# A change to a kernel

A Trainium2 kernel in raw Bass for eight cores. Each change is traced through the code before it is run; then its result is given, and at the end why.

## The inputs

The reference program's inputs, by name, type and shape, before any split over the cores:

~~~text
x: float32 [2, 1024, 256]
cond_1024: float32 [2, 256]
L0_cond_W: float32 [512, 512]
L0_cond_W_b: float32 [512]
L0_cond_U: float32 [512, 256]
L0_cond_U_b: float32 [256]
L0_attn_Wq: float32 [1024, 128]
L0_attn_Wk: float32 [256, 128]
L0_attn_Wv: float32 [256, 128]
L0_attn_Wo: float32 [256, 1024]
L0_attn_q_phase_angle: float32 [16]
L0_attn_alibi_log_slopes: float32 [16]
L0_cond2_W1: float32 [256, 256]
L0_cond2_b1: float32 [256]
L0_cond2_W2: float32 [256, 256]
L0_cond2_b2: float32 [256]
L0_ffn_Wg: float32 [8, 256]
L0_ffn_bg: float32 [8]
L0_ffn_W1: float32 [8, 64, 256]
L0_ffn_W2: float32 [8, 256, 64]
~~~

## The kernel

This version passes the check below. Parts that the changes do not touch are left out, as marked.

~~~python
from contextlib import ExitStack
import concourse.bass as bass
import numpy as np
from concourse import mybir
F32 = mybir.dt.float32
F16 = mybir.dt.float16
U32 = mybir.dt.uint32
I32 = mybir.dt.int32
ACT = mybir.ActivationFunctionType
ALU = mybir.AluOpType
AX = mybir.AxisListType
P = 128
# ... lines 13 to 27 left out
HEADS, GROUPS, HD = 16, 4, 64
REP = HEADS // GROUPS
INNER = HEADS * HD
IC = INNER // P
NB = T // P
KEY_CHUNKS = P // STEPS
QW = P // STRIPES
HALF_T = T // 2
SCORE_SCALE = HD ** -0.5
POS_SCALE = 16.0
PEAK_SCALE = 32.0
MASKED, MASK_STEP = -60000.0, 32.0
RING = 4
LAG = 3
ROUND = 1.5 * 2.0 ** 23
TURN = (6.28125, 0.0019340515136718750, 2 * np.pi - 6.28125 - 0.0019340515136718750)
PI_BELOW = 3.1415925
EXPERTS, RANK = 8, 64
ER = EXPERTS * RANK
MT = ER // P
QB = ROWS // P
FFN_SCALE = 2.0
# ... lines 50 to 55 stand in the diff
            return ctx.enter_context(nc.sbuf_tensor(name, shape, dt))
        kept = Kept()
        kept.ident = sb("ident", [P, P])
        kept.ident16 = sb("ident16", [P, P], F16)
        kept.big_ident, kept.ident_by_key = sb("big_ident", [P, P], F16), sb("ident_by_key", [P, P], F16)
        kept.hist_hi, kept.hist_lo = (sb(name, [P, KT, NB, STEPS, KEY_CHUNKS], F16) for name in ("hist_hi", "hist_lo"))
        kept.stripe_is = sb("stripe_is", [P, STRIPES])
        kept.x_rows = sb("x_rows", [P, KT, ROWS])
        kept.wq_hi, kept.wq_lo = sb("wq_hi", [P, INNER], F16), sb("wq_lo", [P, INNER], F16)
        kept.wkv_hi, kept.wkv_lo = sb("wkv_hi", [P, 2, GROUPS * HD], F16), sb("wkv_lo", [P, 2, GROUPS * HD], F16)
        kept.woT_hi, kept.woT_lo = sb("woT_hi", [P, IC, D], F16), sb("woT_lo", [P, IC, D], F16)
        kept.w1_hi, kept.w1_lo = sb("w1_hi", [P, KT, ER], F16), sb("w1_lo", [P, KT, ER], F16)
        kept.wg_hi, kept.wg_lo = sb("wg_hi", [P, KT, EXPERTS], F16), sb("wg_lo", [P, KT, EXPERTS], F16)
        kept.w2T_hi, kept.w2T_lo = sb("w2T_hi", [P, MT, D], F16), sb("w2T_lo", [P, MT, D], F16)
        kept.bg_wide = sb("bg_wide", [P, EXPERTS])
        kept.gate = sb("gate", [P, KT])
        kept.spread = sb("spread", [64, ER], F16)
        kept.expert_no = sb("expert_no", [P, EXPERTS])
        kept.mask_q = sb("mask_q", [P, P], F16)
        kept.mask_k = sb("mask_k", [P, QW], F16)
        kept.wo_raw, kept.w1_raw, kept.w2_raw = sb("wo_raw", [P, IC, D]), sb("w1_raw", [P, KT, ER]), sb("w2_raw", [P, MT, D])
        kept.wg_raw = sb("wg_raw", [P, KT, EXPERTS])
        kept.select = sb("select", [P, STRIPES, P], F16)
        kept.q_a = sb("q_a", [P, GROUPS, NB, REP, QW], F16)
# ... lines 80 to 88 stand in the diff
    def sem(name):
        return sems.enter_context(nc.semaphore(name))
    w_hi, w_lo = sb("w_hi", [P, 2 * KT, G3], F16), sb("w_lo", [P, 2 * KT, G3], F16)
    bias = sb("bias", [P, GT])
    scaled_bias = sb("scaled_bias", [P, GT])
    h0T = sb("h0T", [P, KT])
    xp_hi, xp_lo = sb("xp_hi", [P, GT, STEPS, CHUNKS], F16), sb("xp_lo", [P, GT, STEPS, CHUNKS], F16)
    wide = [P, KT, CHUNKS]
    starts = [sb(f"start{i}", wide) for i in range(3)]
    h32 = [sb(f"h32_{i}", wide) for i in range(2)]
    rh32, rh_hi, rh_lo = sb("rh32", wide), sb("rh_hi", wide, F16), sb("rh_lo", wide, F16)
    uh32, uh_hi, uh_lo = sb("uh32", wide), sb("uh_hi", wide, F16), sb("uh_lo", wide, F16)
    t32, t_hi, t_lo = sb("t32", wide), sb("t_hi", wide, F16), sb("t_lo", wide, F16)
    r_gate = sb("r_gate", wide)
    u_gate, u_not = [sb(f"u_gate{i}", wide) for i in range(3)], [sb(f"u_not{i}", wide) for i in range(2)]
    zeros = sb("zeros", [P, CHUNKS], F16)
    path = sb("path", [P, KT, STEPS + 1, CHUNKS], F16)
    off = sb("off", wide, F16)
    off_r, off_rh, off_u, off_z, off_c = (sb(name, wide, F16) for name in ("off_r", "off_rh", "off_u", "off_z", "off_c"))
    gap, ahead_of = sb("gap", wide), sb("ahead_of", wide)
    off_sq = sb("off_sq", wide)
    decay, miss, move = sb("decay", wide), sb("miss", wide), sb("move", wide)
# ... lines 111 to 117 left out
    def early_sb(name, shape, dt=F32):
        return beginning.enter_context(nc.sbuf_tensor(name, shape, dt))
# ... lines 120 to 142 left out
    banks = [ctx.enter_context(nc.psum_tensor(f"gru_bank{i}", [P, 512], F32)) for i in range(8)]
# ... lines 144 to 146 left out
    w_in = [[sem(f"w_in{n}_{part}") for part in ("W", "U")] for n in range(2)]
    angle_in, slope_in, small_in, bias_in, h0_in, wq_in, tables_in, stripe_in, rest_in, cond_in, late_in, ident_in, keys_in = (
        sem(name) for name in ("angle_in", "slope_in", "small_in", "bias_in", "h0_in", "wq_in", "tables_in", "stripe_in", "rest_in", "cond_in", "late_in", "ident_in", "keys_in"))
# ... lines 150 to 192 left out
        return a.rearrange("p (h a) -> p h a", a=1).broadcast_to((a.shape[0], a.shape[1], n))
    def sums(bank, l):
        return bank[(l // QUAD) % 2][:, :].rearrange("p (m q j) -> p m q j", m=KT, q=QUAD)[:, :, l % QUAD, :]
    off_bank = [cand_bank, side_bank]
    def off_at(n):
        return off_bank[n % 2][:, :].rearrange("p (s k j) -> p s k j", s=4, k=KT)[:, n // 2 % 4, :, :]
    def quad(a, n):
        return a[:, :, QUAD * n:QUAD * (n + 1), :]
    def four_sums(bank, n):
        return bank[n % 2][:, :].rearrange("p (k q j) -> p k q j", k=KT, q=QUAD)
    QUADS = STEPS // QUAD
    def until_settled(engine, name, one_pass):
        engine.wait_ge(verdict[name], 1)
        engine.sem_inc(verdict[name], -1)
        more = engine.value_load(unsettled[0:1, 0:1], min_val=0, max_val=P)
        with engine.If(more > 0):
            with engine.Fori(0, 2 * CHUNKS):
                again = engine.value_load(unsettled[0:1, 0:1], min_val=0, max_val=P)
                with engine.If(again > 0):
                    one_pass()
                    engine.wait_ge(verdict[name], 1)
# ... lines 214 to 223 stand in the diff
                         ins["xT"].rearrange("(k p) t -> p k t", p=P)[:, :, HALF_T * c:HALF_T * (c + 1)]).then_inc(x_in[c], 16)
        for name, at, part_in in zip(("W", "U"), W_PARTS, w_in[1]):
            sp.dma_start(w_raw[:, KT:2 * KT, at], ins[name][KT * P:2 * KT * P, :].rearrange("(k p) n -> p k n", p=P)).then_inc(part_in, 16)
        sp.dma_start(kept.ident16[:, :], ins["ident16"]).then_inc(ident_in, 16)
        sp.dma_start(kept.ident[:, :], ins["ident"]).then_inc(ident_in, 16)
        sp.dma_start(wkv_raw[:, 0, :], ins["wkT"]).then_inc(tables_in, 16)
        sp.dma_start(wkv_raw[:, 1, :], ins["wvT"]).then_inc(tables_in, 16)
        sp.dma_start(wq_raw[:, :, :, :].rearrange("p h d x -> p (h d x)"), ins["wqT"]).then_inc(wq_in, 16)
        sp.dma_start(kept.stripe_is[:, :], ins["stripe_is"].broadcast_to((P, STRIPES))).then_inc(stripe_in, 16)
        sp.dma_start(c_bias[:, :, :].rearrange("p l k -> p (l k)"), ins["c_bias"]).then_inc(small_in, 16)
        sp.dma_start(c1T[:, :, :], ins["c1T"].rearrange("(k p) n -> p k n", p=P)).then_inc(cond_in, 16)
        sp.dma_start(c2T[:, :, :], ins["c2T"].rearrange("(k p) n -> p k n", p=P)).then_inc(cond_in, 16)
        sp.dma_start(kept.wg_raw[:, :, :], ins["wgT"].rearrange("(k p) n -> p k n", p=P)).then_inc(late_in, 16)
        sp.dma_start(kept.w1_raw[:, :, :], ins["w1T"].rearrange("(k p) n -> p k n", p=P)).then_inc(late_in, 16)
        for n in range(2):
            sp.dma_start(kept.wo_raw[:, 4 * n:4 * n + 4, :], ins["woT"][512 * n:512 * (n + 1), :].rearrange("(c p) d -> p c d", p=P)).then_inc(late_in, 16)
        sp.dma_start(kept.w2_raw[:, :, :], ins["w2T"].rearrange("(m p) d -> p m d", p=P)).then_inc(late_in, 16)
        sp.dma_start(kept.bg_wide[:, :], ins["bg"].broadcast_to((P, EXPERTS))).then_inc(rest_in, 16)
        for k in range(KT):
            sp.dma_start(kept.x_rows[:, k, :], ins["xT_rows"][P * k:P * (k + 1), :]).then_inc(rest_in, 16)
        sp.dma_start(key_rows[64:P, :], ins["key_rows"]).then_inc(keys_in, 16)
        for to, name in ((ident_in_time, "big_ident"), (mask_q_in_time, "mask_q")):
            sp.dma_start(to[:, :], ins[name]).then_inc(keys_in, 16)
        for to, name in ((kept.big_ident, "big_ident"), (kept.mask_k, "mask_k"), (kept.spread, "spread")):
            sp.dma_start(to[:, :], ins[name]).then_inc(rest_in, 16)
        sp.dma_start(kept.expert_no[:, :], ins["expert_no"].broadcast_to((P, EXPERTS))).then_inc(rest_in, 16)
        sp.wait_ge(wq_in, 16)
        sp.wait_ge(tables_in, TABLES)
        sp.wait_ge(rest_in, REST)
# ... lines 253 to 260 stand in the diff
            nonlocal done
            op.then_inc(prepared, 1)
            done += 1
            pool.wait_ge(prepared, done)
        pool.wait_ge(angle_in, 16)
        step(G.tensor_scalar(whole_turns[:, :], angle[:, :], 1 / (2 * np.pi), ROUND, ALU.mult, ALU.add))
        step(G.tensor_scalar(whole_turns[:, :], whole_turns[:, :], ROUND, None, ALU.subtract))
        for part in TURN:
            step(G.tensor_scalar(cos[:, :], whole_turns[:, :], part, None, ALU.mult))
            step(G.tensor_tensor(angle[:, :], angle[:, :], cos[:, :], ALU.subtract))
        G.tensor_scalar(angle[:, :], angle[:, :], PI_BELOW, -PI_BELOW, ALU.min, ALU.max).then_inc(angles_set, 1)
        pool.wait_ge(bias_in, 16)
        G.tensor_scalar(scaled_bias[:, :], bias[:, :], WSCALE, None, ALU.mult).then_inc(bias_set, 1)
        step(G.memset(ones[:, :], 1.0))
        def x_high(c):
            pool.wait_ge(x_in[c], 16)
            at = slice(HALF_CHUNKS * c, HALF_CHUNKS * (c + 1))
            for k in range(KT):
                G.tensor_copy(xT_hi[:, k, :, at], xT[:, k, HALF_T * c:HALF_T * (c + 1)].rearrange("p (j l) -> p l j", l=STEPS)).then_inc(x_hi_set[c], 1)
        x_high(1)
        pool.wait_ge(x_hi_set[1], KT)
        pool.wait_ge(sines_set, 1)
# ... lines 283 to 293 left out
        def rotation():
            pool.wait_ge(wq_in, 16)
            for n in range(2):
# ... lines 297 to 302 left out
                pool.sem_inc(rotated, 1)
# ... lines 304 to 333 left out
        def history():
            for q in range(STEPS):
                pool.wait_ge(hist_hi_set, q + 1)
                G.tensor_tensor(kept.hist_lo[:, :, :, q, :], in_blocks(h32[q % 2][:, :, :]), kept.hist_hi[:, :, :, q, :], ALU.subtract).then_inc(hist_lo_set, 1)
            pool.sem_inc(hist_hi_set, -STEPS)
        def history_from_path():
            pool.wait_ge(path_set, 1 + STEPS)
            pool.wait_ge(off_r_set, 1)
            step(G.memset(miss_sq[:, :, :, :], 0.0))
            for q in range(STEPS):
                last = G.tensor_copy(kept.hist_hi[:, :, :, q, :], in_blocks(path[:, :, q + 1, :]))
            step(last)
        def sizes():
            pool.wait_ge(off_start_set, 2)
            step(G.tensor_scalar(off_sq[:, :, :], rest_up[:, :, 0, :], 1 / UP, None, ALU.mult))
            step(G.tensor_tensor(miss_sq[:, 1, :, :], off_sq[:, :, :], off_sq[:, :, :], ALU.mult))
            for q in range(STEPS - 1):
                pool.wait_ge(off_kept, q + 1)
                step(G.tensor_tensor(in_blocks(off_sq[:, :, :]), kept.hist_lo[:, :, :, q, :], kept.hist_lo[:, :, :, q, :], ALU.mult))
                step(G.tensor_tensor(miss_sq[:, 1, :, :], miss_sq[:, 1, :, :], off_sq[:, :, :], ALU.add))
            pool.sem_inc(off_seen, 1)
# ... lines 355 to 362 stand in the diff
        for name, at, part_in in zip(("W", "U"), W_PARTS, w_in[0]):
            act.dma_start(w_raw[:, 0:KT, at], ins[name][0:KT * P, :].rearrange("(k p) n -> p k n", p=P)).then_inc(part_in, 16)
        act.dma_start(h0T[:, :], ins["cond"]).then_inc(h0_in, 16)
        def weights_high(n, part):
            at = W_PARTS[part]
            act.wait_ge(w_in[n][part], 16)
            for k in range(KT * n, KT * (n + 1)):
                A(w_hi[:, k, at], w_raw[:, k, at], ACT.Copy, scale=WSCALE).then_inc(w_hi_set, 1)
        def x_high(c):
            act.wait_ge(x_in[c], 16)
            at = slice(HALF_CHUNKS * c, HALF_CHUNKS * (c + 1))
            for k in range(KT):
                A(xT_hi[:, k, :, at], xT[:, k, HALF_T * c:HALF_T * (c + 1)].rearrange("p (j l) -> p l j", l=STEPS), ACT.Copy).then_inc(x_hi_set[c], 1)
        act.wait_ge(angles_set, 1)
        A(sin[:, :], angle[:, :], ACT.Sin)
        A(half_sin[:, :], angle[:, :], ACT.Sin, scale=0.5).then_inc(sines_set, 1)
        act.wait_ge(slope_in, 16)
        A(slope[64:67, :], slope[64:67, :], ACT.Exp).then_inc(slope_exp_set, 1)
        act.wait_ge(bias_set, 1)
        A(table_out[:, :], scaled_bias[:, 0:1], ACT.Sigmoid)
        weights_high(0, 0)
# ... lines 384 to 391 left out
        def preparation():
            for j, (raw, hi, _) in enumerate(early):
# ... lines 394 to 454 left out
        def one_pass(first=0, beside=None, layers=None, kept_too=False, path_too=False):
# ... lines 456 to 468 left out
                    keep(q - 1)
                if path_too and q:
                    keep_path(q - 1)
                if beside is not None:
                    next(beside, None)
                if layers and q in layers:
                    layer(*layers[q])
            if kept_too:
                keep(count - 1)
            if path_too:
                keep_path(count - 1)
            act.sem_inc(r_sum, cold - count)
            for counted_up in (u_sum, c_sum_set):
                act.sem_inc(counted_up, -count)
        work = preparation()
        one_pass(STEPS - WARM, work)
        one_pass(0, work)
        one_pass(0, work, {LAYER_AT + 5: (0, c_sig), LAYER_AT + 10: (1, kept.gate)}, path_too=True)
        evaluate()
        for _ in work:
            pass
# ... lines 490 to 497 stand in the diff
            for k in range(KT * n, KT * (n + 1)):
                dve.wait_ge(w_hi_set, 2 * KT * n + KT * part + k % KT + 1)
                V.scalar_tensor_tensor(out=w_lo[:, k, at], in0=w_raw[:, k, at], scalar=WSCALE, in1=w_hi[:, k, at],
                                       op0=ALU.mult, op1=ALU.subtract).then_inc(w_split, 1)
        def x_low(c):
            for k in range(KT):
                dve.wait_ge(x_hi_set[c], k + 1)
                at = slice(HALF_CHUNKS * c, HALF_CHUNKS * (c + 1))
                V.tensor_tensor(xT_lo[:, k, :, at], xT[:, k, HALF_T * c:HALF_T * (c + 1)].rearrange("p (j l) -> p l j", l=STEPS),
                                xT_hi[:, k, :, at], ALU.subtract).then_inc(x_split, 1)
        V.memset(zeros[:, :], 0.0)
        V.memset(kept.v_hi[:, :, :, HD:2 * HD], 1.0).then_inc(warm_set, 1)
        V.memset(kept.v_lo[:, :, :, HD:2 * HD], 0.0)
        V.memset(move[:, :, 0], 0.0)
        weights_low(0, 0)
        x_low(0)
        x_low(1)
        weights_low(0, 1)
        dve.wait_ge(h0_in, 16)
        V.tensor_copy(starts[0][:, :, 0], h0T[:, :]).then_inc(start_set, 1)
        dve.wait_ge(bias_set, 1)
# ... lines 519 to 528 left out
        def warm_up():
# ... lines 530 to 554 left out
            dve.sem_inc(c_set, -WARM)
            for counted_up in (r_set, u_set, uh32_set, t32_set, h32_set):
                dve.sem_inc(counted_up, 1 - WARM)
# ... lines 558 to 619 left out
        def compare_off():
# ... lines 621 to 631 left out
            dve.sem_inc(compared, -3)
# ... lines 633 to 672 left out
        def take_off(precise):
            for counted_up in (r_set, u_set, c_set, h32_set, uh32_set, t32_set):
                dve.sem_inc(counted_up, -STEPS)
            if precise:
                dve.sem_inc(rh32_set, -STEPS)
        ends = h32[(STEPS - 1) % 2]
        moves = 0
        def correct(was, now, last):
# ... lines 681 to 694 left out
            dve.sem_inc(decay_set, 1 - STEPS)
        def compare():
# ... lines 697 to 703 left out
            dve.sem_inc(compared, -3)
        def conclude():
            dve.wait_ge(verdict["dve"], 1)
            dve.sem_inc(verdict["dve"], -1)
            V.tensor_copy(unsettled[:, :], side_bank[0:1, 0:1]).then_inc(verdict["dve"], 1)
            dve.wait_ge(verdict["dve"], 1)
            for name in ("pe", "act", "pool"):
                dve.sem_inc(verdict[name], 1)
        def last_pass():
# ... lines 713 to 715 left out
            dve.sem_inc(hist_lo_set, -STEPS)
            take_off(True)
            conclude()
        def again():
# ... lines 720 to 723 left out
            dve.sem_inc(compared, -2)
            V.tensor_tensor(t_lo[:, :, :], starts[-1][:, :, :], t_hi[:, :, :], ALU.subtract).then_inc(t_lo_set, 1)
            dve.sem_inc(t_hi_set, 1)
            last_pass()
        warm_up()
        for i in range(2):
            steps(starts[i], False, path_too=(i == 1))
            if i == 0:
                take_off(False)
            correct(starts[i], starts[i + 1], i == 1)
        off_start(starts[-1])
        take_off(False)
        evaluate()
        moves += 2
        aim(0)
        moves += 1
        dve.wait_ge(by_set, 3 * QUADS)
        linear_pass(0)
        dve.wait_ge(moved, moves)
        correct_off()
        aim(1)
        moves += 1
        linear_pass(1)
        dve.wait_ge(moved, moves)
# ... lines 748 to 755 stand in the diff
                MM(banks[0][0:HD, 0:GROUPS * HD], kept.v_hi[:, 0, 0, HD:2 * HD], kept.v_hi[:, 0, :, HD:2 * HD], start=True, stop=True)
        pe.wait_ge(warm_set, 1)
        pe.wait_ge(x_in[0], 16)
        keep_warm(36)
        for n, (c, m) in enumerate(units):
            if n >= 8:
                pe.wait_ge(xp_split, n - 7)
            cols, at = slice(P * m, P * (m + 1)), slice(HALF_STEPS * c, HALF_STEPS * (c + 1))
            for half in x_hi_set:
                pe.wait_ge(half, KT)
            for i, (w, x) in enumerate(((w_hi, xT_hi), (w_lo, xT_hi), (w_hi, xT_lo))):
                for k in range(KT):
                    pe.wait_ge(w_split if i == 1 else w_hi_set, KT * (m >= 2 * KT) + k + 1)
                    if i == 2:
                        pe.wait_ge(x_split, 2 * KT)
                    mm = MM(banks[n % 8][:, :], w[:, k, cols], x[:, k, at, :].rearrange("p l j -> p (l j)"), start=(k == 0 and i == 0), stop=(k == KT - 1 and i == 2))
            mm.then_inc(xp_sums, 1)
        pe.wait_ge(w_hi_set, 4 * KT)
        pe.wait_ge(w_split, 4 * KT)
        pe.wait_ge(ident_in, 32)
        pe.wait_ge(xp_split, len(units))
# ... lines 777 to 782 left out
        def products(bank, l, g, of, weights, fresh=False):
# ... lines 784 to 794 left out
        def take(work, count):
            for _, _mm in zip(range(count), work):
                pass
        def one_pass(precise, inputs=(xp_hi, xp_lo), first=0, beside=iter(())):
# ... lines 799 to 842 left out
            pe.sem_inc(t_hi_set, cold - count)
            pe.sem_inc(rh_hi_set, cold - count)
            pe.sem_inc(uh_hi_set, 1 + cold - count)
            if precise:
                for counted_up in (t_lo_set, rh_lo_set):
                    pe.sem_inc(counted_up, -count)
                pe.sem_inc(uh_lo_set, 1 - count)
# ... lines 850 to 888 left out
        def linear_pass(number):
            done = STEPS * number
            pe.wait_ge(rest_up_set, 1)
            for _ in rest_products(0):
# ... lines 893 to 927 left out
        def layers():
            for _ in range(LAYER_AT):
# ... lines 930 to 937 left out
                for m in range(KT):
                    for k in range(KT):
                        mm = MM(side_bank[:, m:m + 1], w[:, k, P * m:P * (m + 1)], rhs[:, k:k + 1],
                                start=(m == 0 and k == 0), stop=True, skip_group_check=True)
                        if m == k == KT - 1:
                            mm.then_inc(layer_sums, 1)
                        yield
        def check():
            pe.wait_ge(counted, 1)
            pe.sem_inc(counted, -1)
            MM(side_bank[0:1, 0:1], apart[:, :], ones[:, :], start=True, stop=True).then_inc(verdict["dve"], 1)
        def last_pass():
            one_pass(True)
            check()
        one_pass(False, (xp_hi,), STEPS - WARM)
        one_pass(False, (xp_hi,))
        one_pass(False, beside=layers())
        evaluate()
        linear_pass(0)
        linear_pass(1)
        keep_warm(8)
# ... lines 959 to 964 stand in the diff
    def sem(name):
        return sems.enter_context(nc.semaphore(f"att_{name}"))
    ident, ident16, big_ident, ident_by_key = kept.ident, kept.ident16, kept.big_ident, kept.ident_by_key
    q_a, k_a, v_hi, v_lo = kept.q_a, kept.k_a, kept.v_hi, kept.v_lo
    q_b, k_b = sb("q_b", [P, GROUPS, NB, REP, QW], F16), sb("k_b", [P, GROUPS, T], F16)
    hist_hi, hist_lo = kept.hist_hi, kept.hist_lo
    mine_hi, mine_lo = sb("mine_hi", [P, ROWS], F16), sb("mine_lo", [P, ROWS], F16)
    peak = sb("peak", [P, 2, GROUPS, NB])
    peak_late = sb("peak_late", [P, GROUPS, NB // 2])
    peak16 = sb("peak16", [P, GROUPS, NB], F16)
    probs = [sb(f"probs{i}", [P, 512]) for i in range(RING)]
    probs_hi = [sb(f"probs_hi{i}", [P, 512], F16) for i in range(RING)]
    probs_lo = [sb(f"probs_lo{i}", [P, 512], F16) for i in range(RING)]
    table_out = sb("att_table_out", [P, 1])
    prob_sums = [sb(f"prob_sums{i}", [P, 2, P]) for i in range(2)]
    share = [sb(f"share{i}", [P, 2, P]) for i in range(2)]
    att = sb("att", [P, IC, ROWS])
    att_hi, att_lo = sb("att_hi", [P, IC, ROWS], F16), sb("att_lo", [P, IC, ROWS], F16)
    x1T, fT = sb("x1T", [P, KT, ROWS]), sb("fT", [P, KT, ROWS])
    f_hi, f_lo = sb("f_hi", [P, KT, ROWS], F16), sb("f_lo", [P, KT, ROWS], F16)
    logits, top = sb("logits", [P, QB, EXPERTS]), sb("top", [P, QB, 8])
# ... lines 986 to 994 left out
    banks = [ctx.enter_context(nc.psum_tensor(f"att_bank{i}", [P, 512], F32)) for i in range(8)]
# ... lines 996 to 1025 left out
    parts_before = [sum(PARTS[kind] for kind, _, _ in sides[:j]) for j in range(len(sides) + 1)]
    copies_before = [sum(kind != "v" for kind, _, _ in sides[:j]) for j in range(len(sides) + 1)]
# ... lines 1028 to 1033 left out
    max_before = [PER_MAX * g + n for g in range(GROUPS) for n in (0, HALF_NB)] + [len(maxima)]
    beside = [[] for _ in tiles]
    before_tiles = [("max", i) for i in range(HALF_NB)] + [("row", 0)]
    for n, count in enumerate((3, 3, 2, 0, 1, 1, 2, 1, 1, 1, 1, 1, 1, 2) + (1,) * PER_GROUP * (GROUPS - 2)):
        done = HALF_NB + sum(op == "max" for ops in beside for op, _ in ops)
        beside[n] += [("max", i) for i in range(done, done + count)]
    beside[3] += [("row", 1)]
    for g in range(1, GROUPS):
        beside[PER_GROUP * (g - 1) + (9 if g == 1 else 8)].append(("row", 2 * g))
        beside[PER_GROUP * g + 2].append(("row", 2 * g + 1))
    turns = before_tiles + [op for ops in beside for op in ops]
    HALF_USED = [HALF_NB, PER_GROUP]
    def max_width(i):
        _, qb, c = maxima[i]
        return min(HALF_T, P * (qb + 1 - HALF_NB * c))
    def first_block(t):
        _, half, kb = tiles[t]
        return max(0, kb - HALF_NB * half)
    def tile_view(buffer, t):
        return buffer[:, 0:P * (HALF_NB - first_block(t))]
    def head_view(bank):
        return bank.rearrange("p (b h i) -> p h b i", b=HALF_NB, h=REP)
# ... lines 1056 to 1070 stand in the diff
            pool.wait_ge(att_hi_set, 2 * g + half + 1)
            G.tensor_tensor(att_lo[:, 2 * g:2 * g + 2, at], att[:, 2 * g:2 * g + 2, at], att_hi[:, 2 * g:2 * g + 2, at], ALU.subtract
                            ).then_inc(att_split, 1)
        def low_parts():
            parts = [(kept.wg_raw, kept.wg_hi, kept.wg_lo, slice(0, KT), slice(0, EXPERTS))]
            parts += [(kept.wo_raw, kept.woT_hi, kept.woT_lo, slice(c, c + 1), slice(0, D)) for c in range(IC)]
            parts += [(kept.w1_raw, kept.w1_hi, kept.w1_lo, slice(k, k + 1), slice(256 * n, 256 * (n + 1))) for k in range(KT) for n in range(2)]
            parts += [(kept.w2_raw, kept.w2T_hi, kept.w2T_lo, slice(m, m + 1), slice(0, D)) for m in range(MT)]
            for raw, hi, lo, row, at in parts:
                yield G.tensor_tensor(lo[:, row, at], raw[:, row, at], hi[:, row, at], ALU.subtract).then_inc(late_split, 1)
        LATE_FROM = 8
        late = low_parts()
        for t in range(len(tiles)):
            r, g, n = t % RING, t // PER_GROUP, t % PER_GROUP
            pool.wait_ge(probs_set, t + 1)
            if t >= RING:
                pool.wait_ge(probs_used, t - RING + 1)
            G.tensor_tensor(tile_view(probs_lo[r], t), tile_view(probs[r], t), tile_view(probs_hi[r], t), ALU.subtract
                            ).then_inc(probs_split, 1)
            if g and n in (FIRST_LOW, SECOND_LOW):
                outputs_low(g - 1, (FIRST_LOW, SECOND_LOW).index(n))
            elif t >= LATE_FROM:
# ... lines 1093 to 1100 stand in the diff
            kind, n, c = sides[j]
            bank = banks[SIDE_BANK[j]]
            act.wait_ge(side_sums, j + 1)
            if kind == "v":
                A(v_hi[:, 2 * n:2 * n + 2, :, 0:HD], bank[:, :].rearrange("p (a g d) -> p a g d", a=2, g=GROUPS), ACT.Copy,
                  scale=1 / WSCALE).then_inc(side_hi, 1)
            else:
                for e in range(2):
                    rows = bank[HD * e:HD * (e + 1), :]
                    if kind == "k":
                        A(k_a[0:HD, 2 * n + e, HALF_T * c:HALF_T * (c + 1)], rows, ACT.Copy, scale=1 / WSCALE).then_inc(side_hi, 1)
                    else:
                        A(q_a[0:HD, n, :, e:REP:2, :], rows.rearrange("p (b a i) -> p b a i", a=2, b=NB), ACT.Copy,
                          scale=1 / WSCALE).then_inc(side_hi, 1)
        def row(i):
            g, half = divmod(i, 2)
            act.wait_ge(row_turned, i + 1)
            A(q_a[96:97, g, HALF_NB * half:HALF_NB * (half + 1), :, :].rearrange("p b h i -> p (b h i)"),
              m_bank[turns.index(("row", i)) % 2][0:1, :], ACT.Copy).then_inc(row_set, 1)
        def pack(g, half):
            act.wait_ge(probs_used, PER_GROUP * g + HALF_USED[half])
            if g:
# ... lines 1123 to 1148 left out
                pack(g, 0)
            for op, i in beside[t]:
                if op == "row":
                    row(i)
        outputs_high(GROUPS - 1, 0)
        pack(GROUPS - 1, 1)
        A(table_out[:, :], ident[:, 0:1], ACT.Gelu)
        outputs_high(GROUPS - 1, 1)
        def hidden_of(q):
            act.wait_ge(h_sums, q + 1)
            A(hidden[:, q, :, :], by_tile(h_bank[q], MT), ACT.Gelu, scale=1 / WSCALE).then_inc(h_set, 1)
        for q in range(QB):
            at = slice(P * q, P * (q + 1))
            act.wait_ge(f_set, KT * (q + 1))
            A(f_hi[:, :, at], fT[:, :, at], ACT.Copy).then_inc(f_hi_set, 1)
        hidden_of(0)
        act.wait_ge(margin_set, 1)
        A(tanh[:, :], margin[:, :], ACT.Tanh, scale=0.5).then_inc(tanh_set, 1)
        hidden_of(1)
        act.wait_ge(weight_turned, 1)
        A(weightT[0:LOW_ROW + EXPERTS, :], turn_bank[0:LOW_ROW + EXPERTS, 0:ROWS], ACT.Copy).then_inc(weightT_set, 1)
# ... lines 1170 to 1177 stand in the diff
        for h, mine in enumerate((mine_hi, mine_lo)):
            V.tensor_copy(mine[:, :], mine_bank[:, ROWS * h:ROWS * (h + 1)]).then_inc(mine_set, 1)
        def side_low(j):
            kind, n, c = sides[j]
            bank = banks[SIDE_BANK[j]]
            at = slice(HALF_T * c, HALF_T * (c + 1))
            for e in range(PARTS[kind]):
                dve.wait_ge(side_hi, parts_before[j] + e + 1)
                if kind == "v":
                    to, of, high = v_lo[:, 2 * n:2 * n + 2, :, 0:HD], bank[:, :].rearrange("p (a g d) -> p a g d", a=2, g=GROUPS), v_hi[:, 2 * n:2 * n + 2, :, 0:HD]
                elif kind == "k":
                    to, of, high = k_b[0:HD, 2 * n + e, at], bank[HD * e:HD * (e + 1), :], k_a[0:HD, 2 * n + e, at]
                else:
                    to, of, high = (q_b[HD:P, n, :, e:REP:2, :],
                                    bank[HD * e:HD * (e + 1), :].rearrange("p (b a i) -> p b a i", a=2, b=NB),
                                    q_a[0:HD, n, :, e:REP:2, :])
                V.scalar_tensor_tensor(out=to, in0=of, scalar=1 / WSCALE, in1=high, op0=ALU.mult, op1=ALU.subtract).then_inc(side_lo, 1)
            if kind == "k":
                V.tensor_copy(k_b[HD:P, 2 * n:2 * n + 2, at], k_a[0:HD, 2 * n:2 * n + 2, at]).then_inc(side_copied, 1)
            elif kind == "q":
                V.tensor_copy(q_b[0:HD, n, :, :, :], q_a[0:HD, n, :, :, :]).then_inc(side_copied, 1)
# ... lines 1199 to 1286 left out
        dve.wait_ge(router, 5)
        V.tensor_tensor(lead[:, :, :], first[:, :, :], second[:, :, :], ALU.subtract).then_inc(router, 1)
        V.tensor_tensor(either[:, :, :], first[:, :, :], second[:, :, :], ALU.add).then_inc(router, 1)
        dve.wait_ge(router, 7)
        dve.wait_ge(tanh_set, 1)
        for to, done in ((weight_split16[:, :, 0:EXPERTS], weight_hi_set), (weight, weight_hi_set)):
            for q in range(QB):
                last = V.scalar_tensor_tensor(out=to[:, q, :], in0=lead[:, q, :], scalar=tanh[:, q:q + 1], in1=either[:, q, :],
                                              op0=ALU.mult, op1=ALU.add)
            last.then_inc(done, 1)
        dve.wait_ge(weight_hi_set, 2)
        V.tensor_tensor(weight_split16[:, :, LOW_ROW:LOW_ROW + EXPERTS], weight[:, :, :], weight_split16[:, :, 0:EXPERTS], ALU.subtract
                        ).then_inc(weight_split, 1)
        for q in range(QB):
            dve.wait_ge(h_set, q + 1)
            dve.wait_ge(weight_sums, q + 1)
            V.tensor_tensor(mixed[:, q, :, :], by_tile(w_bank[q], MT), hidden[:, q, :, :], ALU.mult).then_inc(mixed_set, 1)
        for q in range(QB):
            dve.wait_ge(mixed_hi_set, q + 1)
            V.tensor_tensor(mixed_lo[:, q, :, :], mixed[:, q, :, :], mixed_hi[:, q, :, :], ALU.subtract).then_inc(mixed_split, 1)
        for q in range(QB):
            at = slice(P * q, P * (q + 1))
# ... lines 1309 to 1316 stand in the diff
            bank = banks[SIDE_BANK[j]]
            blocks = slice(HALF_NB * c, HALF_NB * (c + 1))
            if j >= AHEAD:
                pe.wait_ge(side_lo, parts_before[bank_before(j) + 1])
                if SIDE_AT_TILE[j] >= PER_GROUP:
                    pe.wait_ge(att_set, 8)
            if kind == "k":
                cols = slice(P * n, P * (n + 1))
                for i, (w, h) in enumerate(((kept.wkv_hi, hist_hi), (kept.wkv_lo, hist_hi), (kept.wkv_hi, hist_lo))):
                    mm = MM(bank[:, :], w[:, 0, cols], h[:, POS, blocks, :, :].rearrange("p b l j -> p (b l j)"), start=i == 0, stop=i == 2)
            elif kind == "q":
                pe.wait_ge(mine_set, 2)
                for pair in range(2):
                    cols = slice(REP * HD * n + P * pair, REP * HD * n + P * (pair + 1))
                    for i, (w, h) in enumerate(((kept.wq_hi, mine_hi), (kept.wq_lo, mine_hi), (kept.wq_hi, mine_lo))):
                        mm = MM(bank[:, :].rearrange("p (b a i) -> p a b i", a=2, b=NB)[:, pair, :, :], w[:, cols], h[:, :], start=(pair == 0 and i == 0), stop=True,
                                skip_group_check=True)
            else:
                for a in range(2):
                    for i, (h, w) in enumerate(((hist_hi, kept.wkv_hi), (hist_hi, kept.wkv_lo), (hist_lo, kept.wkv_hi))):
                        mm = MM(bank[:, GROUPS * HD * a:GROUPS * HD * (a + 1)], h[:, TOK, 2 * n + a, :, :].rearrange("p l j -> p (l j)"), w[:, 1, :], start=(a == 0 and i == 0), stop=True,
# ... lines 1338 to 1423 left out
        def keep_warm(count, bank=s_bank[1]):
            for _ in range(count):
# ... lines 1426 to 1458 left out
        for q in range(QB):
            mm = MM(turn_bank[0:LOW_ROW + EXPERTS, P * q:P * (q + 1)], weight_split16[:, q, 0:LOW_ROW + EXPERTS], ident16[:, :],
                    start=q == 0, stop=True, skip_group_check=True)
        mm.then_inc(weight_turned, 1)
        keep_warm(4, y_bank[1])
        pe.wait_ge(weightT_set, 1)
        for q in range(QB):
            for m in range(MT):
                mm = MM(by_tile(w_bank[q], MT)[:, m, :], kept.spread[0:LOW_ROW + EXPERTS, P * m:P * (m + 1)],
                        weightT[0:LOW_ROW + EXPERTS, P * q:P * (q + 1)], start=m == 0, stop=True, skip_group_check=True)
            mm.then_inc(weight_sums, 1)
        for q in range(QB):
            if q == 0:
                keep_warm(11, y_bank[1])
            products = ((kept.w2T_hi, mixed_hi), (kept.w2T_lo, mixed_hi), (kept.w2T_hi, mixed_lo))
            pe.wait_ge(mixed_hi_set, q + 1)
            for i, (w, mix) in enumerate(products):
                if mix is mixed_lo:
                    pe.wait_ge(mixed_split, q + 1)
                for k in range(KT):
                    for m in range(MT):
# ... lines 1480 to 1485 stand in the diff
        "bg": (1, EXPERTS), "w1T": (D, ER), "w2T": (ER, D),
        "ident": (P, P), "expert_no": (1, EXPERTS), "stripe_is": (1, STRIPES)}
_INS16 = {"ident16": (P, P), "big_ident": (P, P), "key_rows": (P - HD, T), "mask_q": (P, P), "mask_k": (P, QW), "spread": (64, ER)}
def build_program(nc):
    ins = {name: nc.dram_tensor(f"in_{name}", shape, F32, kind="ExternalInput").ap() for name, shape in _INS.items()}
    ins |= {name: nc.dram_tensor(f"in_{name}", shape, F16, kind="ExternalInput").ap() for name, shape in _INS16.items()}
    out = nc.dram_tensor("outT", (D, ROWS), F32, kind="ExternalOutput").ap()
    build(nc, ins, out)
def constants():
    key_rows = np.zeros((P - HD, T), np.float16)
    key_rows[0:3] = POS_SCALE * np.arange(T)
    key_rows[32] = PEAK_SCALE
    spread = np.zeros((64, ER), np.float16)
    for row in (0, 32):
        spread[row:row + EXPERTS] = np.repeat(np.eye(EXPERTS), RANK, axis=1)
    return {"ident": np.eye(P, dtype=np.float32), "ident16": np.eye(P, dtype=np.float16),
            "big_ident": (MASK_STEP * np.eye(P)).astype(np.float16), "key_rows": key_rows, "spread": spread,
            "expert_no": np.arange(EXPERTS, dtype=np.float32).reshape(1, EXPERTS)}
def stripe_constants(s):
    queries, keys = STRIPES * np.arange(QW) + s, np.arange(P)
    mask = np.where(keys[None, :] > queries[:, None], MASKED, 0.0).astype(np.float16)
# ... lines 1507 to 1526 left out
    for core in range(CORES):
# ... lines 1528 to 1532 left out
    for core in range(CORES):
# ... lines 1534 to 1536 left out
~~~

## The check

Each version is built for the chip and then run in the instruction-level simulator with its race detector on. The run must end, and the outputs must be finite and agree with the reference within bounds. A version can fail by a data race, a semaphore race, a deadlock, NaN or inf, wrong values, a read of memory that it has not written, or a refusal by the build. The simulator fills memory that was never written with NaN and refuses most reads of bytes that still belong to an earlier tile.

## Change 1, to the kernel above

~~~diff
--- before.py
+++ after.py
@@ -50,6 +50,9 @@
 TOK, POS = 0, 1
 class Kept:
     pass
+class Programs:
+    def __init__(self, sync, pool, act, dve, pe):
+        self.sync, self.pool, self.act, self.dve, self.pe = sync, pool, act, dve, pe
 def build(nc, ins, out):
     with ExitStack() as ctx:
         def sb(name, shape, dt=F32):
@@ -80,9 +83,30 @@
         kept.k_a = sb("k_a", [P, GROUPS, T], F16)
         kept.v_hi, kept.v_lo = sb("v_hi", [P, NB, GROUPS, 2 * HD], F16), sb("v_lo", [P, NB, GROUPS, 2 * HD], F16)
         with ExitStack() as phase:
-            gru_phase(nc, phase, ctx, ins, kept)
+            recurrence = gru_phase(nc, phase, ctx, ins, kept)
         with ExitStack() as phase:
-            attention_phase(nc, phase, ctx, out, kept)
+            attention = attention_phase(nc, phase, ctx, out, kept)
+        block = ctx.enter_context(nc.Block())
+        @block.sync
+        def _(sp):
+            recurrence.sync(sp)
+            attention.sync(sp)
+        @block.gpsimd
+        def _(pool):
+            recurrence.pool(pool)
+            attention.pool(pool)
+        @block.scalar
+        def _(act):
+            recurrence.act(act)
+            attention.act(act)
+        @block.vector
+        def _(dve):
+            recurrence.dve(dve)
+            attention.dve(dve)
+        @block.tensor
+        def _(pe):
+            recurrence.pe(pe)
+            attention.pe(pe)
 def gru_phase(nc, ctx, sems, ins, kept):
     def sb(name, shape, dt=F32):
         return ctx.enter_context(nc.sbuf_tensor(name, shape, dt))
@@ -214,10 +238,8 @@
                     engine.sem_inc(verdict[name], -1)
                 engine.nop()
             engine.nop()
-    block = ctx.enter_context(nc.Block())
     TABLES, REST, COND, LATE, KEYS = 16 * 2, 16 * 7, 16 * 2, 16 * 5, 16 * 3
-    @block.sync
-    def _(sp):
+    def run_sync(sp):
         sp.dma_start(angle[:, :], ins["angle"].broadcast_to((P, HEADS))).then_inc(angle_in, 16)
         for c in range(2):
             sp.dma_start(xT[:, :, HALF_T * c:HALF_T * (c + 1)],
@@ -253,8 +275,7 @@
         sp.wait_ge(keys_in, KEYS)
         sp.wait_ge(cond_in, COND)
         sp.wait_ge(late_in, LATE)
-    @block.gpsimd
-    def _(pool):
+    def run_pool(pool):
         G = nc.gpsimd
         done = 0
         def step(op):
@@ -355,8 +376,7 @@
         history_from_path()
         sizes()
         until_settled(pool, "pool", history)
-    @block.scalar
-    def _(act):
+    def run_act(act):
         A = nc.scalar.activation
         act.dma_start(bias[:, :], ins["gru_bias"]).then_inc(bias_in, 16)
         act.dma_start(slope[64:67, :], ins["log_slope"].broadcast_to((3, HEADS))).then_inc(slope_in, 16)
@@ -490,8 +510,7 @@
         for number in range(2):
             linear_pass(number)
         until_settled(act, "act", lambda: one_pass(kept_too=True))
-    @block.vector
-    def _(dve):
+    def run_dve(dve):
         V = nc.vector
         def weights_low(n, part):
             at = W_PARTS[part]
@@ -748,8 +767,7 @@
         compare_off()
         conclude()
         until_settled(dve, "dve", again)
-    @block.tensor
-    def _(pe):
+    def run_pe(pe):
         MM = nc.tensor.matmul
         def keep_warm(count):
             for _ in range(count):
@@ -959,6 +977,7 @@
         check()
         keep_warm(8)
         until_settled(pe, "pe", last_pass)
+    return Programs(run_sync, run_pool, run_act, run_dve, run_pe)
 def attention_phase(nc, ctx, sems, out, kept):
     def sb(name, shape, dt=F32):
         return ctx.enter_context(nc.sbuf_tensor(name, shape, dt))
@@ -1056,15 +1075,12 @@
     def block_view(columns):
         return columns.rearrange("p (b i) -> p b i", i=QW)
     FIRST_PACK, SECOND_PACK, FIRST_HIGH, SECOND_HIGH, FIRST_LOW, SECOND_LOW = 6, 2, 1, 8, 2, 9
-    block = ctx.enter_context(nc.Block())
-    @block.sync
-    def _(sp):
+    def run_sync(sp):
         for q in range(QB):
             sp.wait_ge(out_set, q + 1)
             sp.dma_start(out.rearrange("(m p) t -> p m t", p=P)[:, :, P * q:P * (q + 1)], outT[:, :, P * q:P * (q + 1)]).then_inc(stored, 16)
         sp.wait_ge(stored, 16 * QB)
-    @block.gpsimd
-    def _(pool):
+    def run_pool(pool):
         G = nc.gpsimd
         def outputs_low(g, half):
             at = slice(P * half, P * (half + 1))
@@ -1093,8 +1109,7 @@
                 next(late, None)
         for _ in late:
             pass
-    @block.scalar
-    def _(act):
+    def run_act(act):
         A = nc.scalar.activation
         A(table_out[:, :], ident[:, 0:1], ACT.Exp)
         def side_high(j):
@@ -1170,8 +1185,7 @@
         for q in range(QB):
             act.wait_ge(mixed_set, q + 1)
             A(mixed_hi[:, q, :, :], mixed[:, q, :, :], ACT.Copy).then_inc(mixed_hi_set, 1)
-    @block.vector
-    def _(dve):
+    def run_dve(dve):
         V = nc.vector
         V.memset(weight_split16[:, :, :], 0.0)
         dve.wait_ge(mine_sums, 1)
@@ -1309,8 +1323,7 @@
             dve.wait_ge(out_sums, q + 1)
             V.scalar_tensor_tensor(out=outT[:, :, at], in0=by_tile(out_bank[q], KT), scalar=1 / WSCALE, in1=x1T[:, :, at],
                                    op0=ALU.mult, op1=ALU.add).then_inc(out_set, 1)
-    @block.tensor
-    def _(pe):
+    def run_pe(pe):
         MM, turn = nc.tensor.matmul, nc.tensor.transpose
         def side(j):
             kind, n, c = sides[j]
@@ -1480,6 +1493,7 @@
                         mm = MM(by_tile(out_bank[q], KT)[:, k, :], w[:, m, P * k:P * (k + 1)], mix[:, q, m, :],
                                 start=(i == 0 and k == 0 and m == 0), stop=True, skip_group_check=True)
             mm.then_inc(out_sums, 1)
+    return Programs(run_sync, run_pool, run_act, run_dve, run_pe)
 _INS = {"xT": (D, T), "xT_rows": (D, ROWS), "cond": (P, KT), "W": (2 * D, 2 * D), "U": (2 * D, D), "gru_bias": (P, GT),
         "angle": (1, HEADS), "log_slope": (1, HEADS), "wqT": (P, INNER), "wkT": (P, GROUPS * HD),
         "wvT": (P, GROUPS * HD), "woT": (INNER, D), "c1T": (D, D), "c2T": (D, D), "c_bias": (P, 2 * KT), "wgT": (D, EXPERTS),
~~~

### Trace

1. The hunks, in order.
 - `class Programs` is new: it holds five callables.
 - `build` keeps the two results `recurrence` and `attention`, then opens one `nc.Block()` on the outer `ctx`. Each engine body calls the recurrence part, then the attention part. All SBUF, all eight PSUM banks and all semaphores are involved.
 - In `gru_phase` the local `block` goes and the five bodies become `run_sync` … `run_pe`, which are returned.
 - In `attention_phase` the same is done.
 - No instruction, shape, index or wait count is altered. What disappears is the end of the first block between the two phases, and the instructions are now emitted after both `phase` stacks have closed.

2. Do the Python names still resolve? `nonlocal done` sits in `step`, nested in `run_pool`, where `done = 0` is set. `sb`, `banks`, `until_settled`, `TABLES`, `REST` and the rest are locals of their phase and are captured by closure. The two phases each have their own `banks` and `sem`, so nothing is mixed. Both functions return `Programs(run_sync, run_pool, run_act, run_dve, run_pe)`, and the argument order matches `__init__`. This closes.

3. Do semaphores collide? Both `sem` helpers enter into `sems`, which is the outer `ctx`, so recurrence semaphores remain allocated while attention's are made, under names `att_…`. No number is shared between the phases. `block` is entered on `ctx` after them and so is left before they are released. This closes.

4. Which addresses do the phases share? `gru_phase` allocates into the first `phase` stack, which closes before `attention_phase` allocates. So attention buffers can take the bytes of `w_hi`, `xp_hi`, `unsettled` and others, and `att_bank0..7` take the place of `gru_bank0..7`: eight banks of [128, 512] F32 are 8 x 2 KiB, the whole 16 KiB of PSUM per partition, so the reuse is total. `kept.*` lives on the outer stack and is not reused. Peak space is unchanged, since the stacks still nest the same way.

5. What orders the phases now? Per engine it is program text, but only for the order of issue. Across engines, what remains is the semaphores of the two phases. The Trainium skill states that the engines have their own instruction streams and synchronize only through semaphores. The old code closed one block around all five engines before any attention instruction, which carried orderings that no semaphore expressed.

6. PSUM reuse: can PE overwrite a bank that another engine still reads? PE ends with `check()`, `keep_warm(8)`, `until_settled(pe, ...)`, which waits for `verdict["pe"]` at 1. DVE raises it in `conclude` only after `V.tensor_copy(unsettled[:, :], side_bank[0:1, 0:1])` has completed, as `dve.wait_ge(verdict["dve"], 1)` follows. DVE's earlier PSUM reads fed `compare_off`. ACT's linear-pass results are presumably consumed before that, but those lines are left out. On the printed lines the usual path looks ordered for PSUM.

7. `unsettled`: each engine does `more = engine.value_load(unsettled[0:1, 0:1], ...)` after its verdict. Take DVE: it raises pe, act and pool by 1 each, does its own load, finds 0, and then issues `V.memset(weight_split16[:, :, :], 0.0)` with no wait. ACT likewise issues `A(table_out[:, :], ident[:, 0:1], ACT.Exp)` at once. Pool's load is followed by `pool.wait_ge(probs_set, 1)`, so nothing Pool signals reaches any engine before its first `probs_split`. Any attention write onto the bytes of `unsettled` before then is unordered with Pool's load. Whether an early buffer covers those bytes depends on addresses that are not printed; this is a possible fault, not a certain one.

8. Data brought in by DMA: which waits stood behind the removed block end? SP ends the recurrence with `sp.wait_ge(wq_in, 16)`, `tables_in`, `sp.wait_ge(rest_in, REST)`, `keys_in`, `cond_in`, `late_in`. REST is 16*7 = 112. The increments on `rest_in` are: `bg_wide` 16, `x_rows` 16 per k, then `big_ident`, `mask_k`, `spread` 48, `expert_no` 16. That is 80 + 16*KT, so KT = 2 and the total is 112. The count agrees.

9. Who reads those destinations? `kept.spread` is read by PE in attention: `MM(by_tile(w_bank[q], MT)[:, m, :], kept.spread[0:LOW_ROW + EXPERTS, ...], weightT[...])`. The wait in front is `pe.wait_ge(weightT_set, 1)`, which ACT raises after `turn_bank`; that chain goes back through `weight_split`, `router`, `f_set`, `probs_set`, never to SP. `out_set` is the first thing SP and attention exchange, and there SP only waits.

10. Might another engine have waited on `rest_in` in the recurrence? In the printed lines the only wait on it is SP's. The recurrence takes its own copies of tables under other semaphores: `ident_in_time` and `mask_q_in_time` use `keys_in`, and `stripe_is` uses `stripe_in`. So the `rest_in` group is what only the second phase needs, and SP's wait plus the block end handed it over. Some recurrence lines are left out and a wait there cannot be excluded, but `rest_in` is local to `gru_phase`, so attention's lines cannot name it.

11. Does elapsed time close it? The DMAs are issued at the start and the recurrence is long, so bytes will have landed and values would be right. Time is not an order: the Trainium skill's DMA page says the completion semaphore is the ordering a kernel author has. PE's read of `kept.spread` and the DMA's write have no chain between them, since SP's wait raises nothing for PE. A race detector sees two accesses to the same SBUF bytes that nothing orders.

12. `late_in` buffers: `kept.wg_raw`, `kept.w1_raw` and others are read by Pool in `low_parts`. The high halves come from lines left out, so a wait on `late_in` may exist there; Pool's chain through `probs_set` from ACT could carry it. Undecided and not needed.

13. Deadlock: SP's recurrence waits depend only on DMAs; attention's waits are unaltered in count and order per engine. No new cycle appears.

14. Weighing: names, semaphores, space and progress close. The handover of the `rest_in` tensors has lost its only printed order on every schedule, and the reuse of `unsettled` is a possible second. Values should come out right in time, so the expected failure is the race detector's report of an unordered DMA write and engine read, or of reused scratch, rather than a wrong number.

Verdict before the run: it fails with a data race (chance of passing: 13 in 100).

### Result

The version failed with a data race.

~~~text
RaceCondition: Single-core race (core 0)
READ(big_ident) without proper synchronization with prior op WRITE(big_ident) that updates rest_in to 64, but this READ only waited on rest_in >= 48. The prior op is SDMA packets on HWDGE queue of SP (qSPDynamicHW) engines 0,1,2,3,4,5,6,7,8,9,10,11,12,13,14,15 (#25 on engine 0).
Prior Instruction I-77 :  SP DMACopy out=[dt.float16@big_ident_set:[[128, 128], [1, 128]]] in=[dt.float16@in_big_ident_set:[[128, 128], [1, 128]]] queue=qSPDynamicHW mode=Copy oob_is_err=True cce_op=AluOpType.bypass single_packet=False ant_dge_precooked=True  update:S[rest_in]+=16
Current Instruction I-7390 :  PE Matmult out=[dt.float32@att_bank2_set:[[512, 128], [1, 128]]] in=[dt.float16@mask_q_set:[[128, 128], [1, 128]], dt.float16@big_ident_set:[[128, 128], [1, 128]]] start_tensor_calc=False stop_tensor_calc=True tile_size=(128, 128) tile_position=(0, 0)  update:S[att_peak_sums]++1
~~~

## Why change 1 failed

Another version passed the same check. Against the failing version:

~~~diff
--- before.py
+++ after.py
@@ -86,26 +86,32 @@
             recurrence = gru_phase(nc, phase, ctx, ins, kept)
         with ExitStack() as phase:
             attention = attention_phase(nc, phase, ctx, out, kept)
+        loaded = ctx.enter_context(nc.semaphore("loaded"))
         block = ctx.enter_context(nc.Block())
         @block.sync
         def _(sp):
             recurrence.sync(sp)
+            sp.sem_inc(loaded, 1)
             attention.sync(sp)
         @block.gpsimd
         def _(pool):
             recurrence.pool(pool)
+            pool.wait_ge(loaded, 1)
             attention.pool(pool)
         @block.scalar
         def _(act):
             recurrence.act(act)
+            act.wait_ge(loaded, 1)
             attention.act(act)
         @block.vector
         def _(dve):
             recurrence.dve(dve)
+            dve.wait_ge(loaded, 1)
             attention.dve(dve)
         @block.tensor
         def _(pe):
             recurrence.pe(pe)
+            pe.wait_ge(loaded, 1)
             attention.pe(pe)
 def gru_phase(nc, ctx, sems, ins, kept):
     def sb(name, shape, dt=F32):
~~~

The rule comes from the message and from the Trainium skill's DMA page: a read of bytes that a DMA writes must be ordered behind that DMA's completion, which its full count on its completion semaphore shows.

On `rest_in`, SP issues `bg_wide` (16), two `x_rows` transfers (48) and then `big_ident`, which brings the count to 64. PE's attention matmul I-7390 reads `kept.big_ident`, but its ordering chain reaches only `rest_in` at 48. The line supplying that 48 is not printed. The printed wait that covers 64 is SP's `sp.wait_ge(rest_in, REST)` with REST = 112, and after it SP signals nobody.

Before the change, the end of the recurrence's `nc.Block()` held all engines until SP had passed that wait. With one block, PE goes straight from `recurrence.pe(pe)` to attention.

The repair puts `sp.sem_inc(loaded, 1)` after all of SP's recurrence waits and `pe.wait_ge(loaded, 1)`, with its three siblings on the other engines, before attention. This is a real cure of the load handover, because the increment follows the full counts.

On a chip the order is missing too: the skill says only the full count means that all data landed, and PE has only the smaller one. The load is issued long before the read, so whether stale bytes would appear was not run.

The trace in hindsight. The forecast was right. Steps 8 to 11 decided it: SP's waits hand nothing to PE once the block end is gone. The trace named `kept.spread`; the reported tensor is `kept.big_ident`, from the same `rest_in` group, whose reading matmul stands in left-out lines.

The message shows PE ordered behind `rest_in >= 48`, though in the printed lines the only wait on `rest_in` is SP's.

The recounts hold: REST 112, 80 + 16*KT, KT = 2.

Step 6 and step 12 rested on left-out lines; step 7 on unprinted addresses. The passing version leaves step 7's order as it was, because `loaded` does not wait for Pool's load; its pass settles nothing about the chip.

To carry over. When two blocks are merged into one, list every DMA semaphore whose full count only the issuing engine waited for at the old block's end, even if another engine is ordered behind a smaller count, and check that each later reader on another engine has its own chain that shows the DMA whose bytes it reads complete.
